# A change to a kernel

A Trainium2 kernel in raw Bass for eight cores. Each change is traced through the code before it is run; then its result is given, and at the end why.

## The inputs

From the reference program:

~~~python
kernel_name = 'mk_recurrent_d1_jaxref_1024_c9a68d'
def setup_inputs(seed: int = 0):
    np.random.seed(seed)
    _w = jnp.asarray
    def _L0_attn_setup():
        import jax, jax.numpy as jnp
        import numpy as np
        B, L, E, H, G, W, D = (2, 4096, 1024, 16, 2, 256, 64)
        def _rope(q, k, sin, cos):
            qe, qo = (q[..., ::2], q[..., 1::2])
            ke, ko = (k[..., ::2], k[..., 1::2])
            q_rot = jnp.concatenate([qe * cos - qo * sin, qe * sin + qo * cos], axis=-1)
            k_rot = jnp.concatenate([ke * cos - ko * sin, ke * sin + ko * cos], axis=-1)
            return (q_rot, k_rot)
        key = jax.random.key(seed)
        ks = jax.random.split(key, 8)
        kv_dim = E // (H // G)
        s = 0.02
        return {'x': jax.random.normal(ks[0], (B, L, E), jnp.float32), 'Wq1': jax.random.normal(ks[1], (E, E), jnp.float32) * s, 'Wq2': jax.random.normal(ks[2], (E, E), jnp.float32) * s, 'Wk1': jax.random.normal(ks[3], (E, kv_dim), jnp.float32) * s, 'Wk2': jax.random.normal(ks[4], (E, kv_dim), jnp.float32) * s, 'Wv': jax.random.normal(ks[5], (E, kv_dim), jnp.float32) * s, 'Wout': jax.random.normal(ks[6], (E, E), jnp.float32) * s, 'bout': jnp.zeros((E,), jnp.float32), 'lq1': jnp.full((D,), 0.1, jnp.float32), 'lk1': jnp.full((D,), 0.1, jnp.float32), 'lq2': jnp.full((D,), -0.1, jnp.float32), 'lk2': jnp.full((D,), -0.1, jnp.float32)}
    _L0_attn_in = _L0_attn_setup()
    def _L0_ffn_setup():
        import jax, jax.numpy as jnp
        import numpy as np
        DIM = 1024
        HIDDEN = 3072
        SCALE = 1.0 / 127.0
        def _dequant(w_int, dtype):
            return w_int.astype(dtype) * jnp.asarray(SCALE, dtype)
        key = jax.random.key(seed)
        k_x, k_g, k_u, k_d = jax.random.split(key, 4)
        x = jax.random.normal(k_x, (4, 2048, DIM), dtype=jnp.float32)
        w_gate = jax.random.randint(k_g, (HIDDEN, DIM), -127, 128, dtype=jnp.int32)
        w_up = jax.random.randint(k_u, (HIDDEN, DIM), -127, 128, dtype=jnp.int32)
        w_down = jax.random.randint(k_d, (DIM, HIDDEN), -127, 128, dtype=jnp.int32)
        return {'x': x, 'w_gate': w_gate, 'w_up': w_up, 'w_down': w_down}
    _L0_ffn_in = _L0_ffn_setup()
    _d = {
        "L0_attn_x": _L0_attn_in["x"],
        "L0_attn_Wq1": _L0_attn_in["Wq1"],
        "L0_attn_Wq2": _L0_attn_in["Wq2"],
        "L0_attn_Wk1": _L0_attn_in["Wk1"],
        "L0_attn_Wk2": _L0_attn_in["Wk2"],
        "L0_attn_Wv": _L0_attn_in["Wv"],
        "L0_attn_Wout": _L0_attn_in["Wout"],
        "L0_attn_bout": _L0_attn_in["bout"],
        "L0_attn_lq1": _L0_attn_in["lq1"],
        "L0_attn_lk1": _L0_attn_in["lk1"],
        "L0_attn_lq2": _L0_attn_in["lq2"],
        "L0_attn_lk2": _L0_attn_in["lk2"],
        "L0_ffn_w_gate": _L0_ffn_in["w_gate"],
        "L0_ffn_w_up": _L0_ffn_in["w_up"],
        "L0_ffn_w_down": _L0_ffn_in["w_down"],
    }
    _x0 = _d["L0_attn_x"]
    _d["L0_attn_x"] = jax.random.normal(jax.random.fold_in(jax.random.key(seed), 1), (2, 16384, 1024), dtype=_x0.dtype)
    del _x0
    return _d
~~~

## The kernel

This version passes the check below. Parts that the changes do not touch are left out, as marked.

~~~python
import numpy as np
from contextlib import ExitStack
import concourse.bass as bass
import concourse.mybir as mybir
from concourse.bass_utils import run_bass_kernel_spmd
F32 = mybir.dt.float32
BF16 = mybir.dt.bfloat16
I32 = mybir.dt.int32
AF = mybir.ActivationFunctionType
ALU = mybir.AluOpType
AX = mybir.AxisListType
B, L, E, H, G, W, D = 2, 16384, 1024, 16, 2, 256, 64
HID = 3072
# ... lines 14 to 16 left out
AW = 2176
ACH = AW // 128
HT = 512
NH = QPC // HT
NGRP = NH // 2
EPS = 1e-5
INV127 = 1.0 / 127.0
C_GATE = 0.5 * INV127
C_DOWN = 0.25 * INV127 ** 3
# ... lines 26 to 43 stand in the diff
NST = SPG * NGRP
NU = 256
NJ = 8 * NH
NEND = NST + 3
NA = 3
NG = 6
NX = 4
UNITS = []
for _s in range(NST):
    _u = sum(map(len, UNITS))
    UNITS.append(list(range(_u, min(_u + (2 if NM <= _s < SPG else 1), NU))))
assert sum(map(len, UNITS)) == NU
STEP_OF = {u: s for s, us in enumerate(UNITS) for u in us}
def _core_tables(qq):
    inv = np.exp(np.arange(0, D, 2, dtype=np.float64) * (-np.log(10000.0) / D))
    pos = (2048 * qq + np.arange(AW, dtype=np.float64))[None, :]
# ... lines 60 to 68 left out
    return (i // NM) * SPG + i % NM
def d_step(dd):
    return (dd // ND) * SPG + NM + dd % ND
def recip_step(v):
    return STEP_OF[2 * v + 1] + 1
def combine_step(u):
    r = recip_step(u // 2)
# ... lines 76 to 88 stand in the diff
    OUT_STEP.append(max(d_step(_j), value_step(8 * (_j // 8) + 7) + 1, OUT_STEP[-1] + 1 if _j else 0))
OUT_AT = {s: j for j, s in enumerate(OUT_STEP)}
assert len(VALUE_AT) == NU // 4 and max(OUT_STEP) < NST
LN_AT = {SPG * g + 45 + 2 * c: 8 * g + c for g in range(NGRP - 1) for c in range(8)}
SHARED = []
for _s in range(NEND):
    SHARED += [("op", OUT_AT[_s])] if _s in OUT_AT else []
    SHARED += [("av", VALUE_AT[_s])] if _s in VALUE_AT else []
TURN = {use: n for n, use in enumerate(SHARED)}
Q_AT = {STEP_OF[16 * (b - 2) + 8] + 2: b for b in range(2, ACH)}
def build_nc():
    nc = bass.Bass("TRN2", target_bir_lowering=False)
    ap = lambda name, shape, dt, kind: nc.dram_tensor(name, shape, dt, kind=kind).ap()
    x_attn = ap("x_attn", [AW, E], F32, "ExternalInput")
    x_ffn = ap("x_ffn", [QPC, E], F32, "ExternalInput")
    x_res = ap("x_res", [NJ * 128, HT], F32, "ExternalInput")
    wk_f = ap("wk_f", [128, 2048], F32, "ExternalInput")
    wv_f = ap("wv_f", [128, 1024], F32, "ExternalInput")
    wq_f = ap("wq_f", [NPS * 128, 2048], F32, "ExternalInput")
# ... lines 108 to 111 left out
    wd_i = ap("wd_i", [8 * 128, HID], I32, "ExternalInput")
    tcos = ap("tcos", [128, AW], F32, "ExternalInput")
    tsin = ap("tsin", [128, AW], F32, "ExternalInput")
# ... lines 115 to 117 left out
    scr_wd = ap("scr_wd", [8 * 128, HID], BF16, "Internal")
    scr_q = ap("scr_q", [ACH, 2, 128, 1024], BF16, "Internal")
    with ExitStack() as ctx:
        sb = lambda n, s, d: ctx.enter_context(nc.sbuf_tensor(n, s, d))
        mksem = lambda n: ctx.enter_context(nc.semaphore(n))
# ... lines 123 to 125 left out
        bcol = sb("bcol", [128, 8], F32)
        lamt = sb("lamt", [128, 8], F32)
        lamc = sb("lamc", [128, 8], F32)
        k_sb = [sb(f"k_sb{i}", [128, AW], BF16) for i in range(2)]
        v_tm = sb("v_tm", [128, ACH, 128], BF16)
        xn_fm = sb("xn_fm", [128, 8, 2 * HT], BF16)
        wgut = [sb(f"wgut{i}", [128, 16, 128], BF16) for i in range(NWB)]
        q_sb = [sb(f"q_sb{i}", [128, 2, 2, 4, 128], BF16) for i in range(2)]
        s_const = mksem("s_const")
        s_iden = mksem("s_iden")
# ... lines 136 to 147 stand in the diff
                    e.dma_start(out=q_sb[b % 2][r0:r0 + 32].rearrange("p i b s t -> p i (b s t)"),
                                in_=scr_q[b, half].rearrange("(i h r) x -> h r i x", i=2, h=2)[hh]
                                ).then_inc(s_qb[b % 2], 16)
        s_lv = mksem("s_lv")
        s_lm = mksem("s_lm")
        s_lr = mksem("s_lr")
        s_lb = mksem("s_lb")
        s_le = mksem("s_le")
        s_lc = mksem("s_lc")
        s_bo = mksem("s_bo")
        s_xa = [mksem(f"s_xa{i}") for i in range(4)]
        s_tab = [mksem(f"s_tab{i}") for i in range(NTB)]
        s_wk = mksem("s_wk")
        s_wks = mksem("s_wks")
        s_wq = [mksem(f"s_wq{i}") for i in range(NPS)]
# ... lines 163 to 170 left out
        s_axv = mksem("s_axv")
        s_pj = mksem("s_pj")
        s_r1 = mksem("s_r1")
        s_r2 = mksem("s_r2")
        s_q1 = mksem("s_q1")
        s_q2 = mksem("s_q2")
        s_pv = mksem("s_pv")
        s_vv = mksem("s_vv")
        with ExitStack() as c1:
# ... lines 180 to 185 stand in the diff
            wk_sb = sb1("wk_sb", [128, 8, 256], BF16)
            wv_sb = sb1("wv_sb", [128, 8, 128], BF16)
            wq_sb = sb1("wq_sb", [128, NPS, 8, 256], BF16)
            cos_sb = [sb1(f"cos_sb{i}", [128, TB[i][1]], F32) for i in range(NTB)]
# ... lines 190 to 196 stand in the diff
            ve = sb1("ve", [128, NCK], F32)
            rstd = sb1("rstd", [128, NCK], F32)
            abias = sb1("abias", [128, NCK], F32)
            lv_sb = sb1("lv_sb", [1, 256], F32)
            dots = sb1("dots", [1, 130], F32)
            bo_sb = sb1("bo_sb", [128, 8], F32)
            ps_e = [ps1(f"ps_e{i}", [128, 512], F32) for i in range(2)]
            ps_o = [ps1(f"ps_o{i}", [128, 512], F32) for i in range(2)]
            ps_x = [ps1(f"ps_x{i}", [128, 8, 128], BF16) for i in range(2)]
            ps_v = ps1("ps_v", [128, 512], F32)
            ps_lam = ps1("ps_lam", [128, 2], F32)
            def chunk_src(i):
                c = ORDER[i]
                if c < ACH:
                    return x_attn[c * 128:(c + 1) * 128, :]
                return x_ffn[(c - ACH) * 128:(c - ACH + 1) * 128, :]
# ... lines 213 to 225 stand in the diff
                    def rsqrt(i):
                        e.wait_ge(s_amv, i + 1)
                        e.tensor_tensor(ve[:, i:i + 1], mvb[:, i, 1:2], epsb[:], ALU.add).then_inc(s_ave, 1)
                        e.wait_ge(s_ave, i + 1)
# ... lines 230 to 267 stand in the diff
                        e.tensor_tensor(d2, cut(rt[2]), cut(rt[3]), ALU.add).then_inc(s_q2, 1)
                @blk.sync
                def _(e):
                    def load_x(i):
                        if i >= 4:
                            e.wait_ge(s_axe, i - 3)
                        e.dma_start(out=xa_f32[i % 4][:], in_=chunk_src(i)).then_inc(s_xa[i % 4], 16)
                    def load_tab(tb):
# ... lines 276 to 292 stand in the diff
                                r0 = g * 64 + half * 32
                                e.dma_start(out=k_sb[br][r0:r0 + 32, t0:t1],
# ... lines 295 to 320 stand in the diff
                        e.wait_ge(s_axe, i + 1)
                        if i >= 2:
                            e.wait_ge(s_axv, i - 1)
                        for k in range(8):
                            ins = e.transpose(ps_x[i % 2][:, k, :], xa_tm[i % 2][:, k * 128:(k + 1) * 128],
# ... lines 326 to 336 stand in the diff
                        for half, ps in ((0, ps_e), (1, ps_o)):
# ... lines 338 to 371 stand in the diff
                @blk.vector
                def _(e):
                    def stats(i):
                        buf = xa_f32[i % 4]
                        e.wait_ge(s_xa[i % 4], 16 * (i // 4 + 1))
                        e.bn_stats(bnb[:, i % 2, 0:6], buf[:, 0:512])
                        e.bn_stats(bnb[:, i % 2, 6:12], buf[:, 512:1024]).then_inc(s_ast, 1)
                        e.wait_ge(s_ast, i + 1)
                        e.bn_aggr(mvb[:, i, :], bnb[:, i % 2, :]).then_inc(s_amv, 1)
                    def shift(i):
# ... lines 382 to 390 stand in the diff
                        if pp >= 1:
                            e.wait_ge(s_q1, pp)
                        cs, sn = cos_sb[tb][:], sin_sb[tb][:]
                        pe, po = ps_e[pp % 2][:, 0:tn], ps_o[pp % 2][:, 0:tn]
                        e.tensor_tensor(rt[0][:, 0:tn], pe, cs, ALU.mult)
                        e.tensor_tensor(rt[1][:, 0:tn], po, sn, ALU.mult).then_inc(s_r1, 1)
                        if pp >= 1:
                            e.wait_ge(s_q2, pp)
                        e.tensor_tensor(rt[2][:, 0:tn], pe, sn, ALU.mult)
                        e.tensor_tensor(rt[3][:, 0:tn], po, cs, ALU.mult).then_inc(s_r2, 1)
# ... lines 401 to 405 left out
                    def evict_x(i):
                        e.wait_ge(s_axt, i + 1)
                        e.tensor_copy(chunk_dst(i), ps_x[i % 2][:]).then_inc(s_axv, 1)
                    for i in range(4):
                        stats(i)
                        if i >= 1:
                            shift(i - 1)
                        if i >= 2:
                            evict_x(i - 2)
                    shift(3)
                    evict_x(2)
# ... lines 417 to 432 stand in the diff
                                            ALU.mult).then_inc(s_lm, 1)
# ... lines 434 to 440 stand in the diff
                            e.wait_ge(s_lc, 1)
                            e.tensor_scalar(lamt[:, 5:6], lamt[:, 4:5], 0.8, None, ALU.add).then_inc(s_lc, 1)
                            e.wait_ge(s_lc, 2)
                            e.tensor_scalar(lamt[:, 6:7], lamt[:, 5:6], 0.1, 0.9,
                                            ALU.max, ALU.min).then_inc(s_lc, 1)
                            e.wait_ge(s_lc, 3)
                            for i in range(4):
                                ins = e.tensor_scalar(lamc[:, 2 * i + 1:2 * i + 2], lamt[:, 6:7], -1.0, None,
                                                      ALU.mult)
                                if i == 3:
                                    ins.then_inc(s_lamc, 1)
                @blk.scalar
                def _(e):
                    def normalise(i):
                        e.wait_ge(s_xa[i % 4], 16 * (i // 4 + 1))
                        e.wait_ge(s_abi, i + 1)
                        if i >= 2:
                            e.wait_ge(s_axt, i - 1)
                        e.activation(xa_tm[i % 2][:], xa_f32[i % 4][:], AF.Identity,
                                     bias=abias[:, i:i + 1], scale=rstd[:, i:i + 1]).then_inc(s_axe, 1)
                    def evict_x(i):
                        e.wait_ge(s_axt, i + 1)
                        e.activation(chunk_dst(i), ps_x[i % 2][:], AF.Identity,
# ... lines 464 to 488 stand in the diff
        s_wo = mksem("s_wo")
        s_x = mksem("s_x")
        s_xw = [mksem(f"s_xw{i}") for i in range(NX)]
        s_out = [mksem(f"s_out{i}") for i in range(NX)]
        s_st = mksem("s_st")
        s_mv = mksem("s_mv")
# ... lines 495 to 517 left out
        with ExitStack() as c2:
# ... lines 519 to 551 left out
            with nc.Block("main") as blk:
                @blk.gpsimd
                def _(e):
# ... lines 555 to 559 left out
                    def rsqrt(c):
                        e.wait_ge(s_mv, c + 1)
                        e.tensor_tensor(ve2[:], mvb2[:, 1:2], epsb[:], ALU.add).then_inc(s_ve, 1)
                        e.wait_ge(s_ve, c + 1)
                        if c >= 1:
                            e.wait_ge(s_xe, c)
                        e.tensor_tensor(rstd2[:], ve2[:], mhalf[:], ALU.pow).then_inc(s_rd, 1)
                    def signs(v):
# ... lines 568 to 570 left out
                        e.tensor_tensor(rl[:, v % 4, :], rz[:, v % 4, :], lamc[:], ALU.mult).then_inc(s_rl, 1)
                    def scale(u):
# ... lines 573 to 575 left out
                        e.tensor_tensor(p4, p4, rl[:, (u // 2) % 4, i:i + 4].unsqueeze(2).to_broadcast([128, 4, 256]),
                                        ALU.mult).then_inc(s_sc, 1)
                    def add_x(j):
                        e.wait_ge(s_pr, j + 1)
                        e.wait_ge(s_xw[j % NX], 16 * (j // NX + 1))
                        e.tensor_tensor(xw[j % NX][:], xw[j % NX][:], g_sb[j % NG][:], ALU.add).then_inc(s_os, 1)
                    for s in range(NEND):
# ... lines 583 to 591 stand in the diff
                                        in_=wout[128 * k:128 * k + 256, :].rearrange("(k p) n -> p k n", p=128)
                                        ).then_inc(s_wo, 16)
                        for v in RECIP_AT.get(s, []):
                            signs(v)
                            scale(2 * v)
                            scale(2 * v + 1)
                        if s - 1 in LN_AT:
                            rsqrt(LN_AT[s - 1])
# ... lines 600 to 602 left out
                def _(e):
# ... lines 604 to 614 left out
                    def load_down(dd):
                        ct = dd % 8
                        if dd < 8:
                            e.wait_ge(s_pd[ct], 16)
                        if dd >= NWD:
                            e.wait_ge(s_ga, d_step(dd - NWD) + 1)
                        e.dma_start(out=wd_sb[dd % NWD][:].rearrange("p k n -> p (k n)"),
                                    in_=scr_wd[ct * 128:(ct + 1) * 128, :]).then_inc(s_wd[dd % NWD], 16)
# ... lines 623 to 626 left out
                    def transpose_d(u):
                        qd, c = divmod(u, 4)
# ... lines 629 to 633 left out
                    def transpose_x(c):
# ... lines 635 to 637 left out
                        e.dma_start_transpose(out=xn_fm[:, :, (c % 8) * 128:(c % 8 + 1) * 128],
                                              in_=xn_tm[:]).then_inc(s_xv, 16)
                    def store(j):
                        e.wait_ge(s_os, j + 1)
                        e.dma_start(out=out[j * 128:(j + 1) * 128, :], in_=xw[j % NX][:]).then_inc(s_out[j % NX], 16)
                    for s in range(NEND):
                        if s < NM and s % 2 == 0:
                            store_tile(s // 2)
# ... lines 646 to 654 stand in the diff
                            load_down((s - 24) // 6)
                        if NM < s <= NST and not is_m(s - 1) and d_index(s - 1) + NWD < ND * NGRP:
                            load_down(d_index(s - 1) + NWD)
                        if s in Q_AT:
                            b = Q_AT[s]
                            e.wait_ge(s_s, 16 * (b - 2) + 8)
# ... lines 661 to 666 left out
                        for u in COMBINE_AT.get(s - 1, []):
# ... lines 668 to 677 left out
                def _(e):
                    def scores(u):
                        t, c = divmod(u, 8)
                        n, qt = divmod(t, 2)
                        b = n + qt
                        if u == 0 or u == 16 * 15:
                            e.wait_ge(s_kc[u // 240], 16 * 8)
# ... lines 685 to 688 left out
                        for p in range(2):
                            for h in range(2):
                                po = 64 * h
                                ins = e.matmul(ps_s[(2 * u + h) % 3][:, p, :],
# ... lines 693 to 695 left out
                                if p == 1 and h == 1:
                                    ins.then_inc(s_s, 1)
                    def bank_free(use):
# ... lines 699 to 701 left out
                        grp, r = divmod(w, 2 * NM + ND)
                        if r >= 2 * NM:
                            e.wait_ge(s_u, d_step(grp * ND + r - 2 * NM) + 1)
                        elif r % 2 == 0:
# ... lines 706 to 708 left out
                    def gate(i):
                        w, hf = divmod(i, 2)
# ... lines 711 to 715 left out
                        elif hf == 0:
                            e.wait_ge(s_w[w % NWB], 16 * ((w - 24) // NWB + 1))
                        bank_free(gate_use(i))
                        for k in range(8):
                            ins = e.matmul(ps_f[gate_use(i) % 3][:], wgut[w % NWB][:, k, :], half_of(xn_fm[:, k, :], hf),
                                           start=(k == 0), stop=(k == 7))
                            if k == 7:
                                ins.then_inc(s_ga, 1)
                    def up(i):
                        w, hf = divmod(i, 2)
                        bank_free(gate_use(i) + 1)
                        for k in range(8):
                            ins = e.matmul(ps_f[(gate_use(i) + 1) % 3][:], wgut[w % NWB][:, 8 + k, :],
                                           half_of(xn_fm[:, k, :], hf), start=(k == 0), stop=(k == 7))
                            if k == 7:
                                ins.then_inc(s_up, 1)
                    def down(dd, part):
                        grp, r = divmod(dd, ND)
                        hf = r // 8
                        if part == 0:
# ... lines 736 to 739 left out
                        elif r == 0:
                            e.wait_ge(s_h, NM * grp + 45)
                        for k in range(12 * part, 12 * part + 12):
# ... lines 743 to 746 left out
                            ins = e.matmul(ps_f[down_use(dd) % 3][:], wd_sb[dd % NWD][:, k, :],
                                           half_of(h_sb[:, k, :], hf), start=(k == 0), stop=(k == 23))
                            if k == 23:
                                ins.then_inc(s_ga, 1)
# ... lines 751 to 755 left out
                    def values(qd):
                        shared_free(("av", qd))
                        ps = ps_m[TURN["av", qd] % 2]
                        n = qd // 4
                        for c in range(4):
                            e.wait_ge(s_dt[c], 16 * (qd + 1))
                        for kb in range(2):
                            for g in range(2):
                                ins = e.matmul(ps[64 * g:64 * g + 64, :].rearrange("p (c t) -> p c t", t=128),
                                               v_tm[:, n + kb, 64 * g:64 * g + 64],
                                               dT_sb[qd % 2][:, :, 2 * g + kb, :],
                                               start=(kb == 0), stop=(kb == 1))
                                if kb == 1 and g == 1:
                                    ins.then_inc(s_av, 1)
                    def project_out(j):
                        hh, ct = divmod(j, 8)
# ... lines 772 to 775 left out
                        for k in range(8):
                            ins = e.matmul(ps_m[TURN["op", j] % 2][:], wout_sb[:, k, ct * 128:(ct + 1) * 128],
                                           a_sb[hh % NA][:, k, :], start=(k == 0), stop=(k == 7))
                            if k == 7:
                                ins.then_inc(s_ow, 1)
                    for s in range(NST):
# ... lines 782 to 796 left out
                        if s in VALUE_AT:
                            values(VALUE_AT[s])
                @blk.vector
                def _(e):
# ... lines 801 to 816 left out
                    def gate_out(j):
                        e.wait_ge(s_ow, j + 1)
                        e.wait_ge(s_u, d_step(j) + 1)
                        if j == 0:
                            e.wait_ge(s_bc, 1)
                        g = g_sb[j % NG][:]
                        e.scalar_tensor_tensor(g, ps_m[TURN["op", j] % 2][:], bcol[:, j % 8:j % 8 + 1], g,
                                               ALU.add, ALU.mult).then_inc(s_pr, 1)
                    def gate_in(s):
                        e.wait_ge(s_th, s + 1)
                        if is_m(s):
# ... lines 828 to 830 left out
                            e.scalar_tensor_tensor(u_sb[i % 2][:], tnh[s % 2][:], 1.0, ps_f[gate_use(i) % 3][:],
                                                   ALU.add, ALU.mult).then_inc(s_u, 1)
                        else:
# ... lines 834 to 836 left out
                            e.scalar_tensor_tensor(g_sb[dd % NG][:], tnh[s % 2][:], 1.0,
                                                   ps_f[down_use(dd) % 3][:], ALU.add, ALU.mult).then_inc(s_u, 1)
                    def hidden(i):
                        e.wait_ge(s_up, i + 1)
                        e.wait_ge(s_u, m_step(i) + 1)
                        e.tensor_tensor(half_of(h_sb[:, i % NM // 2, :], i % 2), ps_f[(gate_use(i) + 1) % 3][:],
                                        u_sb[i % 2][:], ALU.mult).then_inc(s_h, 1)
                    for s in range(NEND):
# ... lines 845 to 849 left out
                        if s - 2 in LN_AT:
                            c = LN_AT[s - 2]
                            e.wait_ge(s_rd, c + 1)
                            e.scalar_tensor_tensor(abias2[:], mvb2[:, 0:1], -1.0, rstd2[:],
                                                   ALU.mult, ALU.mult).then_inc(s_bi, 1)
# ... lines 855 to 858 left out
                        for v in RECIP_AT.get(s, []):
                            recips(v)
                        for u in COMBINE_AT.get(s, []):
# ... lines 862 to 872 left out
                def _(e):
                    def exps(u, h):
# ... lines 875 to 877 left out
                        for p in range(2):
                            i = 2 * h + p
                            zi = 4 * (u % 2) + i
                            ins = e.activation(p_sb[u % 4][:, h, p, :], ps_s[(2 * u + h) % 3][:, p, :], AF.Exp,
                                               bias=negm[:, u % 4, i:i + 1], scale=1.0,
                                               accum_out=zs[:, (u // 2) % 4, zi:zi + 1])
                            if p == 1:
                                ins.then_inc(s_p, 1)
                    def evict_a(qd):
                        t, ch = divmod(qd, 2)
                        hh, tt = divmod(t, 4)
# ... lines 889 to 891 left out
                        e.activation(a_sb[hh % NA][:, 4 * ch:4 * ch + 4, tt * 128:(tt + 1) * 128],
                                     ps_m[TURN["av", qd] % 2][:].rearrange("p (c t) -> p c t", t=128),
                                     AF.Identity, bias=zbias[:], scale=C_DOWN).then_inc(s_ae, 1)
                    def normalise(c):
                        e.wait_ge(s_bi, c + 1)
                        if c >= 1:
                            e.wait_ge(s_xv, 16 * c)
                        e.activation(xn_tm[:], xc[:], AF.Identity,
                                     bias=abias2[:], scale=rstd2[:]).then_inc(s_xe, 1)
                    def tanh(s):
# ... lines 902 to 905 left out
                        e.activation(tnh[s % 2][:], ps_f[use % 3][:], AF.Tanh, bias=zbias[:],
                                     scale=C_GATE if is_m(s) else C_DOWN).then_inc(s_th, 1)
                    for s in range(NST):
# ... lines 909 to 913 left out
                        if s - 2 in LN_AT:
                            normalise(LN_AT[s - 2])
# ... lines 916 to 929 left out
def make_in_maps(x, wq1, wq2, wk1, wk2, wv_, wout_, bout_, lvec, wg, wu, wd):
# ... lines 931 to 937 left out
    wk_f = _k_major(wk, even(range(4)) + odd(range(4)))
    wv_f = _k_major(wv_, list(range(128)))
# ... lines 940 to 942 left out
    for core in range(NCORE):
# ... lines 944 to 947 left out
        in_maps.append(dict(
            x_attn=np.ascontiguousarray(x[b, 2048 * qq:2048 * qq + AW, :]),
            x_ffn=xq, x_res=x_res,
            wq_f=wq_f, wk_f=wk_f, wv_f=wv_f, wout=wout_, bout=bout_,
            lvec=lvec, wgu_i=wgu, wd_i=wdt,
# ... lines 953 to 955 left out
def kernel(L0_attn_x, L0_attn_Wq1, L0_attn_Wq2, L0_attn_Wk1, L0_attn_Wk2,
# ... lines 957 to 968 left out
    res = run_bass_kernel_spmd(nc, in_maps, core_ids=list(range(NCORE)))
# ... lines 970 to 975 left out
~~~

## The check

Each version is built for the chip and then run in the instruction-level simulator with its race detector on. The run must end, and the outputs must be finite and agree with the reference within bounds. A version can fail by a data race, a semaphore race, a deadlock, NaN or inf, wrong values, a read of memory that it has not written, or a refusal by the build. The simulator fills memory that was never written with NaN and refuses most reads of bytes that still belong to an earlier tile. The race detector takes semaphore waits and drains, with what follows from them, as order. Queue order serves between TensorE's matmuls and transposes, except in the row-tile case below; on another engine it does not order a compute instruction's write after an earlier compute instruction's read, whatever the distance. It also counts as data races, when nothing orders them, two engines on one PSUM bank and 32-partition quadrant, reads included; two matmuls from different row tiles of one tiling mode into one bank and quadrant; and two Pool instructions in which different Q7 cores both read or both write the same 16 partitions, the cores being counted from each operand's start partition. A wait on an engine's compute instruction covers its earlier compute instructions. Most reads of SBUF or PSUM bytes last written under another tensor's name are refused, padding included.

## Change 1, to the kernel above

~~~diff
--- before.py
+++ after.py
@@ -26,18 +26,32 @@
 TB = [(0, 512), (512, 512), (1024, 512), (1536, 512), (2048, 128)]
 NTB = len(TB)
 NCK = ACH + 8
-ORDER = [*range(12), 17, 12, 13, 14, 15, 18, 19, 16, 20, 21, 22, 23, 24]
-SLOT = dict(zip(range(4, NCK), [2, 4, 6, 8, 10, 12, 14, 15, 17, 19, 20, 22, 23, 25, 26, 28, 29, 31, 32, 34, 35]))
+NPS = 8
+PAIRS = [(0, p) for p in range(4)] + [(1, p) for p in range(4)]
+PAIRS += [(tb, p) for p in range(4, 9) for tb in (0, 1)]
+PAIRS += [(tb, p) for p in range(9) for tb in (2, 4)]
+PAIRS += [(3, p) for p in range(9)]
+NPP = len(PAIRS)
+IDX = {pair: pp for pp, pair in enumerate(PAIRS)}
+ORDER = [*range(12), 16, 17, 18, 19, 12, 13, 14, 15, 20, 21, 22, 23, 24]
+SLOT = dict(zip(range(4, NCK), [2, 3, 3, 3, 8, 9, 11, 12, 13, 15, 16, 17, 20, 24, 28, 32, 36, 38, 39, 41, 42]))
 NEED = [max(ORDER.index(c) for c in range(t0 // 128, (t0 + tn) // 128)) + 1 for t0, tn in TB]
-NPS = 8
-NPP = 9 * NTB
+VALUES_AT = {16: 0, 18: 1, 34: 2, 36: 4, 44: 3}
+VALUE_ORDER = list(VALUES_AT.values())
+EVICT_V_AFTER = {14: 0, 15: 1, 19: 2, 20: 4}
+STORE_Q_AT = {10: (0, 0), 11: (1, 0), 18: (0, 1), 19: (1, 1), 28: (2, 0), 29: (4, 0), 36: (2, 1), 37: (4, 1), 42: (3, 0)}
+CAST_WD_AT = {6: 0, 10: 1, 14: 2, 19: 3, 25: 4}
 NWB = 3
 NWD = 3
-STATS_AT = {SLOT[i] - 4: i for i in range(5, NCK)}
-SHIFT_AT = {p + 1: i for p, i in STATS_AT.items()}
-XT_AT = {p: i for i, p in SLOT.items()}
-LOADX_AT = {max(SLOT[i] - 8, 0): i for i in range(7, NCK)}
-assert len(LOADX_AT) == NCK - 7
+def by_step(f, items):
+    at = {}
+    for i in items:
+        at.setdefault(f(i), []).append(i)
+    return at
+XT_AT = by_step(lambda i: SLOT[i], range(4, NCK))
+STATS_AT = by_step(lambda i: i - 3 if i < 8 else SLOT[i] - 3, range(4, NCK))
+SHIFT_AT = by_step(lambda i: min(i - 2, 4) if i < 8 else SLOT[i] - 2, range(4, NCK))
+LOADX_AT = by_step(lambda i: SLOT[i - 4] - 1, range(8, NCK))
 NM = 48
 ND = 16
 SPG = NM + ND
@@ -76,13 +90,8 @@
     return r + 2 if u % 2 and not NM <= r + 1 <= SPG + 1 else r + 1
 def value_step(qd):
     return combine_step(4 * qd + 3) + 2
-def by_step(f, n):
-    at = {}
-    for i in range(n):
-        at.setdefault(f(i), []).append(i)
-    return at
-RECIP_AT = by_step(recip_step, NU // 2)
-COMBINE_AT = by_step(combine_step, NU)
+RECIP_AT = by_step(recip_step, range(NU // 2))
+COMBINE_AT = by_step(combine_step, range(NU))
 VALUE_AT = {value_step(qd): qd for qd in range(NU // 4)}
 OUT_STEP = []
 for _j in range(NJ):
@@ -136,12 +145,16 @@
         s_lamc = mksem("s_lamc")
         s_kc = [mksem(f"s_kc{i}") for i in range(2)]
         s_bc = mksem("s_bc")
-        s_qs = [mksem(f"s_qs{i}") for i in range(NTB)]
+        s_qs = [[mksem(f"s_qs{i}{j}") for j in range(2)] for i in range(NTB)]
         s_cv = [mksem(f"s_cv{i}") for i in range(24)]
         s_pd = [mksem(f"s_pd{i}") for i in range(8)]
         s_qb = [mksem(f"s_qb{i}") for i in range(2)]
+        def cast_wd(e, ct):
+            e.dma_start(out=scr_wd[ct * 128:(ct + 1) * 128, :],
+                        in_=wd_i[ct * 128:(ct + 1) * 128, :]).then_inc(s_pd[ct], 16)
         def load_q(e, b):
-            e.wait_ge(s_qs[min(b // 4, NTB - 1)], 16 * 2)
+            for part in range(2):
+                e.wait_ge(s_qs[min(b // 4, NTB - 1)][part], 16 * 2)
             for hh in range(2):
                 for half in range(2):
                     r0 = hh * 64 + half * 32
@@ -180,6 +193,7 @@
             sb1 = lambda n, s, d: c1.enter_context(nc.sbuf_tensor(n, s, d))
             ps1 = lambda n, s, d: c1.enter_context(nc.psum_tensor(n, s, d))
             rst = [[sb1(f"rst{i}{h}", [128, 4, NPS, 128], BF16) for h in range(2)] for i in range(2)]
+            rst += [rst[0], rst[1], [sb1(f"rst4{h}", [128, 1, NPS, 128], BF16) for h in range(2)]]
             kst = [sb1(f"kst{h}", [128, AW], BF16) for h in range(2)]
             ident_sb = sb1("ident_sb", [128, 128], BF16)
             ones1 = sb1("ones1", [1, 128], F32)
@@ -190,7 +204,8 @@
             sin_sb = [sb1(f"sin_sb{i}", [128, TB[i][1]], F32) for i in range(NTB)]
             xa_f32 = [sb1(f"xa_f32_{i}", [128, E], F32) for i in range(4)]
             xa_tm = [sb1(f"xa_tm{i}", [128, E], BF16) for i in range(2)]
-            xna_fm = [sb1(f"xna_fm{i}", [128, 8, 512], BF16) for i in range(2)]
+            xna_fm = [sb1(f"xna_fm{i}", [128, 8, 512], BF16) for i in range(3)]
+            xna_fm += [xna_fm[0], sb1("xna_fm4", [128, 8, 128], BF16)]
             rt = [sb1(f"rt{i}", [128, 512], F32) for i in range(4)]
             bnb = sb1("bnb", [128, 2, 12], F32)
             mvb = sb1("mvb", [128, NCK, 2], F32)
@@ -213,13 +228,12 @@
             def chunk_dst(i):
                 c = ORDER[i]
                 j = c % 4 if c < ACH else c - ACH
-                buf = xna_fm[(c // 4) % 2] if c < ACH else xn_fm
+                buf = xna_fm[c // 4] if c < ACH else xn_fm
                 return buf[:, :, j * 128:j * 128 + 128]
             with nc.Block("proj") as blk:
                 @blk.gpsimd
                 def _(e):
                     e.dma_start(out=ident_sb[:], in_=iden).then_inc(s_iden, 16)
-                    e.dma_start(out=wk_sb[:].rearrange("p k n -> p (k n)"), in_=wk_f).then_inc(s_wk, 16)
                     def load_wq(t):
                         e.dma_start(out=wq_sb[:, t].rearrange("p k n -> p (k n)"),
                                     in_=wq_f[t * 128:(t + 1) * 128, :]).then_inc(s_wq[t], 16)
@@ -230,38 +244,40 @@
                         e.tensor_tensor(rstd[:, i:i + 1], ve[:, i:i + 1], mhalf[:],
                                         ALU.pow).then_inc(s_ars, 1)
                     e.wait_ge(s_const, 1)
-                    for i in range(5):
-                        rsqrt(i)
-                        if i in (1, 3, 4):
-                            load_wq(i // 2 if i < 4 else 2)
-                    e.wait_ge(s_bo, 16)
-                    e.tensor_scalar(bcol[:], bo_sb[:], C_DOWN, None, ALU.mult).then_inc(s_bc, 1)
+                    rsqrt(0)
+                    e.dma_start(out=wk_sb[:].rearrange("p k n -> p (k n)"), in_=wk_f).then_inc(s_wk, 16)
+                    rsqrt(1)
+                    rsqrt(2)
+                    load_wq(0)
+                    rsqrt(3)
+                    load_wq(1)
                     for pp in range(NPP):
-                        tb, p = divmod(pp, 9)
+                        tb, p = PAIRS[pp]
                         t0, tn = TB[tb]
-                        if pp in STATS_AT:
-                            rsqrt(STATS_AT[pp])
-                        if pp < NPS - 3:
-                            load_wq(pp + 3)
+                        for i in STATS_AT.get(pp, []):
+                            rsqrt(i)
+                        if pp % 2 == 0 and pp // 2 + 2 < NPS:
+                            load_wq(pp // 2 + 2)
                         if pp == 5:
                             e.dma_start(out=wv_sb[:].rearrange("p k n -> p (k n)"), in_=wv_f).then_inc(s_wv, 16)
-                        if 10 <= pp < 34 and pp % 3 == 1:
-                            ct = (pp - 10) // 3
-                            e.dma_start(out=scr_wd[ct * 128:(ct + 1) * 128, :],
-                                        in_=wd_i[ct * 128:(ct + 1) * 128, :]).then_inc(s_pd[ct], 16)
-                        if pp in (27, 30, 33):
-                            m = (pp - 27) // 3
+                        if pp == 9:
+                            e.wait_ge(s_bo, 16)
+                            e.tensor_scalar(bcol[:], bo_sb[:], C_DOWN, None, ALU.mult).then_inc(s_bc, 1)
+                        if pp in CAST_WD_AT:
+                            cast_wd(e, CAST_WD_AT[pp])
+                        if pp in (39, 41, 43):
+                            m = (pp - 39) // 2
                             e.dma_start(out=wgut[m][:].rearrange("p k n -> p (k n)"),
                                         in_=wgu_i[m * 128:(m + 1) * 128, :]).then_inc(s_cv[m], 16)
                         if p == 0:
                             d1, d2 = kst[0][:, t0:t0 + tn], kst[1][:, t0:t0 + tn]
                             cut = lambda a: a[:, 0:tn]
                         else:
-                            d1 = rst[tb % 2][0][:, 0:tn // 128, p - 1, :]
-                            d2 = rst[tb % 2][1][:, 0:tn // 128, p - 1, :]
+                            d1 = rst[tb][0][:, 0:tn // 128, p - 1, :]
+                            d2 = rst[tb][1][:, 0:tn // 128, p - 1, :]
                             cut = lambda a: a[:, 0:tn].rearrange("p (j t) -> p j t", t=128)
-                            if p == 1 and tb >= 2:
-                                e.wait_ge(s_qs[tb - 2], 16 * 2)
+                            if tb in (2, 3) and p % 4 == 1:
+                                e.wait_ge(s_qs[tb - 2][p // 4], 16 * 2)
                         e.wait_ge(s_r1, pp + 1)
                         e.tensor_tensor(d1, cut(rt[0]), cut(rt[1]), ALU.subtract).then_inc(s_q1, 1)
                         e.wait_ge(s_r2, pp + 1)
@@ -276,17 +292,17 @@
                         t0, tn = TB[tb]
                         e.dma_start(out=cos_sb[tb][:], in_=tcos[:, t0:t0 + tn]).then_inc(s_tab[tb], 16)
                         e.dma_start(out=sin_sb[tb][:], in_=tsin[:, t0:t0 + tn]).then_inc(s_tab[tb], 16)
-                    def store_q(tb):
+                    def store_q(tb, part):
                         b0, n = TB[tb][0] // 128, TB[tb][1] // 128
-                        e.wait_ge(s_q1, 9 * tb + 9)
-                        e.wait_ge(s_q2, 9 * tb + 9)
+                        e.wait_ge(s_q1, IDX[tb, 4 * part + 4] + 1)
+                        e.wait_ge(s_q2, IDX[tb, 4 * part + 4] + 1)
                         for half in range(2):
-                            e.dma_start(out=scr_q[b0:b0 + n, half].rearrange("j r x -> r j x"),
-                                        in_=rst[tb % 2][half][:, 0:n].rearrange("r j a t -> r j (a t)")
-                                        ).then_inc(s_qs[tb], 16)
+                            e.dma_start(out=scr_q[b0:b0 + n, half].rearrange("j r (a t) -> r j a t", t=128)
+                                        [:, :, 4 * part:4 * part + 4],
+                                        in_=rst[tb][half][:, 0:n, 4 * part:4 * part + 4, :]).then_inc(s_qs[tb][part], 16)
                     def copy_k(part, t0, t1, last):
-                        e.wait_ge(s_q1, 9 * last + 1)
-                        e.wait_ge(s_q2, 9 * last + 1)
+                        e.wait_ge(s_q1, last + 1)
+                        e.wait_ge(s_q2, last + 1)
                         for half in range(2):
                             for i in range(4):
                                 br, g = divmod(i, 2)
@@ -295,26 +311,31 @@
                                             in_=kst[half][32 * i:32 * i + 32, t0:t1]).then_inc(s_kc[part], 16)
                     for i in range(4):
                         load_x(i)
-                        if i == 1:
-                            load_tab(0)
+                    load_tab(0)
+                    for i in range(4, 8):
+                        load_x(i)
+                    load_tab(1)
                     e.dma_start(out=bo_sb[:], in_=bout).then_inc(s_bo, 16)
                     e.dma_start(out=lv_sb[:], in_=lvec).then_inc(s_lv, 16)
-                    for i in range(4, 7):
-                        load_x(i)
                     for pp in range(NPP):
-                        if pp in LOADX_AT:
-                            load_x(LOADX_AT[pp])
-                        if pp in (4, 11, 17, 18):
-                            load_tab({4: 1, 11: 2, 17: 3, 18: 4}[pp])
-                        if pp % 9 == 2 and pp >= 9:
-                            store_q(pp // 9 - 1)
-                        if pp == 16:
+                        for i in LOADX_AT.get(pp, []):
+                            load_x(i)
+                        if pp in (9, 11, 22):
+                            load_tab({9: 2, 11: 4, 22: 3}[pp])
+                        if pp in STORE_Q_AT:
+                            store_q(*STORE_Q_AT[pp])
+                        if pp == 21:
+                            copy_k(0, 0, 1536, IDX[2, 0])
+                        if pp == 23:
                             for b in range(2):
                                 load_q(e, b)
-                        if pp == 31:
-                            copy_k(0, 0, 2048, 3)
-                    copy_k(1, 2048, AW, 4)
-                    store_q(NTB - 1)
+                        if pp == 39:
+                            copy_k(1, 1536, AW, IDX[3, 0])
+                    for i in range(2):
+                        e.wait_ge(s_kc[i], 16 * 8)
+                        for tb in (2, 4):
+                            e.wait_ge(s_qs[tb][i], 16 * 2)
+                    store_q(3, 1)
                 @blk.tensor
                 def _(e):
                     def transposes(i):
@@ -326,11 +347,15 @@
                                               ident_sb[:])
                             if k == 7:
                                 ins.then_inc(s_axt, 1)
-                    def pair(tb, p):
-                        pp = 9 * tb + p
+                    def pair(pp):
+                        tb, p = PAIRS[pp]
                         tn = TB[tb][1]
-                        if tb == 0:
-                            e.wait_ge(s_wks if p == 0 else s_wq[p - 1], 1 if p == 0 else 16)
+                        if p == 0:
+                            e.wait_ge(s_axv, NEED[tb])
+                        if pp == 0:
+                            e.wait_ge(s_wks, 1)
+                        elif tb == 0:
+                            e.wait_ge(s_wq[p - 1], 16)
                         if pp >= 2:
                             e.wait_ge(s_r1, pp - 1)
                             e.wait_ge(s_r2, pp - 1)
@@ -338,34 +363,34 @@
                             for k in range(8):
                                 w = wk_sb[:, k, half * 128:half * 128 + 128] if p == 0 else \
                                     wq_sb[:, p - 1, k, half * 128:half * 128 + 128]
-                                ins = e.matmul(ps[pp % 2][:, 0:tn], w, xna_fm[tb % 2][:, k, 0:tn],
+                                ins = e.matmul(ps[pp % 2][:, 0:tn], w, xna_fm[tb][:, k, 0:tn],
                                                start=(k == 0), stop=(k == 7))
                                 if half == 1 and k == 7:
                                     ins.then_inc(s_pj, 1)
                     def values(tb):
-                        if tb == 0:
+                        vi = VALUE_ORDER.index(tb)
+                        if vi == 0:
                             e.wait_ge(s_wv, 16)
                         else:
-                            e.wait_ge(s_vv, tb)
+                            e.wait_ge(s_vv, vi)
                         nj = TB[tb][1] // 128
                         for j in range(nj):
                             for k in range(8):
                                 ins = e.matmul(ps_v[:, j * 128:(j + 1) * 128],
-                                               xna_fm[tb % 2][:, k, j * 128:(j + 1) * 128], wv_sb[:, k, :],
+                                               xna_fm[tb][:, k, j * 128:(j + 1) * 128], wv_sb[:, k, :],
                                                start=(k == 0), stop=(k == 7))
                                 if j == nj - 1 and k == 7:
                                     ins.then_inc(s_pv, 1)
                     e.wait_ge(s_iden, 16)
                     for i in range(4):
                         transposes(i)
-                    for tb in range(NTB):
-                        e.wait_ge(s_axv, NEED[tb])
-                        for p in range(9):
-                            pair(tb, p)
-                            if 9 * tb + p in XT_AT:
-                                transposes(XT_AT[9 * tb + p])
-                        values(tb)
-                        if tb == 0:
+                    for pp in range(NPP):
+                        pair(pp)
+                        for i in XT_AT.get(pp, []):
+                            transposes(i)
+                        if pp in VALUES_AT:
+                            values(VALUES_AT[pp])
+                        if pp == 16:
                             e.wait_ge(s_lr, 1)
                             e.matmul(ps_lam[:], ones1[:], dots[:, 128:130],
                                      start=True, stop=True).then_inc(s_lb, 1)
@@ -382,9 +407,9 @@
                         e.wait_ge(s_ars, i + 1)
                         e.scalar_tensor_tensor(abias[:, i:i + 1], mvb[:, i, 0:1], -1.0, rstd[:, i:i + 1],
                                                ALU.mult, ALU.mult).then_inc(s_abi, 1)
-                    def rope(tb, p):
-                        pp = 9 * tb + p
-                        t0, tn = TB[tb]
+                    def rope(pp):
+                        tb, p = PAIRS[pp]
+                        tn = TB[tb][1]
                         e.wait_ge(s_pj, pp + 1)
                         if p == 0:
                             e.wait_ge(s_tab[tb], 16 * 2)
@@ -417,16 +442,13 @@
                     e.wait_ge(s_wk, 16)
                     e.tensor_scalar(wk_sb[:], wk_sb[:], 0.125, None, ALU.mult).then_inc(s_wks, 1)
                     evict_x(3)
-                    stats(4)
-                    shift(4)
                     for pp in range(NPP):
-                        tb, p = divmod(pp, 9)
-                        if pp in STATS_AT:
-                            stats(STATS_AT[pp])
-                        if pp in SHIFT_AT:
-                            shift(SHIFT_AT[pp])
-                        rope(tb, p)
-                        if pp == 2:
+                        for i in STATS_AT.get(pp, []):
+                            stats(i)
+                        for i in SHIFT_AT.get(pp, []):
+                            shift(i)
+                        rope(pp)
+                        if pp == 7:
                             e.wait_ge(s_lv, 16)
                             e.tensor_tensor(dots[:, 0:64], lv_sb[:, 0:64], lv_sb[:, 64:128], ALU.mult)
                             e.tensor_tensor(dots[:, 64:128], lv_sb[:, 128:192], lv_sb[:, 192:256],
@@ -434,7 +456,7 @@
                             e.wait_ge(s_lm, 1)
                             e.tensor_reduce(dots[:, 128:129], dots[:, 0:64], AX.X, ALU.add)
                             e.tensor_reduce(dots[:, 129:130], dots[:, 64:128], AX.X, ALU.add).then_inc(s_lr, 1)
-                        if pp == 18:
+                        if pp == 22:
                             e.wait_ge(s_le, 1)
                             e.tensor_tensor(lamt[:, 4:5], lamt[:, 2:3], lamt[:, 3:4],
                                             ALU.subtract).then_inc(s_lc, 1)
@@ -464,25 +486,24 @@
                                      bias=zbias[:], scale=1.0).then_inc(s_axv, 1)
                     def evict_v(tb):
                         b0, n = TB[tb][0] // 128, TB[tb][1] // 128
-                        e.wait_ge(s_pv, tb + 1)
+                        e.wait_ge(s_pv, VALUE_ORDER.index(tb) + 1)
                         e.activation(v_tm[:, b0:b0 + n, :].rearrange("p j d -> p (j d)"),
                                      ps_v[:, 0:n * 128], AF.Identity, bias=zbias[:], scale=1.0).then_inc(s_vv, 1)
                     e.wait_ge(s_const, 1)
-                    for i in range(5):
-                        normalise(i)
-                    for pp in range(NPP):
-                        tb, p = divmod(pp, 9)
-                        if pp in SHIFT_AT:
-                            normalise(SHIFT_AT[pp])
-                        if pp - 1 in XT_AT:
-                            evict_x(XT_AT[pp - 1])
-                        if p == 1 and tb >= 1:
-                            evict_v(tb - 1)
-                        if pp == 11:
+                    for i in range(NCK + 1):
+                        if i < NCK:
+                            normalise(i)
+                        if i - 1 >= 4 and i != 8:
+                            evict_x(i - 1)
+                        if i == 7:
+                            evict_x(7)
+                        if i - 1 in EVICT_V_AFTER:
+                            evict_v(EVICT_V_AFTER[i - 1])
+                        if i - 1 == 14:
                             e.wait_ge(s_lb, 1)
                             e.activation(lamt[:, 2:4], ps_lam[:], AF.Exp,
                                          bias=zbias[:], scale=1.0).then_inc(s_le, 1)
-                    evict_v(NTB - 1)
+                    evict_v(3)
         s_w = [mksem(f"s_w{i}") for i in range(NWB)]
         s_cs = [mksem(f"s_cs{i}") for i in range(NWB)]
         s_wd = [mksem(f"s_wd{i}") for i in range(NWD)]
@@ -583,9 +604,10 @@
                         if s < NM and s % 2 == 0 and NWB <= s // 2 + 2 < 24:
                             cast_tile(s // 2 + 2)
                         if s == 9:
-                            e.wait_ge(s_qs[NTB - 1], 16 * 2)
                             for i in range(2):
-                                e.wait_ge(s_kc[i], 16 * 8)
+                                e.wait_ge(s_qs[3][i], 16 * 2)
+                        if s in (3, 5, 7):
+                            cast_wd(e, 5 + (s - 3) // 2)
                         if s in (11, 17, 23, 29):
                             k = (s - 11) // 3
                             e.dma_start(out=wout_sb[:, k:k + 2, :],
@@ -646,9 +668,8 @@
                         if is_m(s) and s % 2 == 0 and 24 <= m_index(s) // 2 + 2 < 24 * NGRP:
                             load_tile(m_index(s) // 2 + 2)
                         if s == 14:
-                            e.wait_ge(s_qs[NTB - 1], 16 * 2)
                             for i in range(2):
-                                e.wait_ge(s_kc[i], 16 * 8)
+                                e.wait_ge(s_qs[3][i], 16 * 2)
                             for j in range(NX):
                                 load_xw(j)
                         if s in (24, 30, 36):
~~~

### Trace

1. The diff, in order.
 - Tables: `PAIRS` replaces tb-major order. New `ORDER`, `SLOT`, `VALUES_AT`, `EVICT_V_AFTER`, `STORE_Q_AT`, `CAST_WD_AT`; the step maps become lists.
 - `by_step` moves up and takes an iterable.
 - `s_qs` becomes `[tb][part]`; new `cast_wd`; `load_q` waits for both parts.
 - `rst` gets aliases for tb 2, 3 and a small buffer for 4. `xna_fm` gets a third buffer, an alias at 3 and `xna_fm4`.
 - Pool: prologue, `load_wq`, `bcol`, casts, `rst` waits.
 - Sync: loads, tables, half stores, `copy_k` split at 1536, new tail waits.
 - Tensor: `pair(pp)`, `values` by `VALUE_ORDER`, `ps_lam` at 16.
 - Vector and scalar: list loops, a chunk-driven scalar loop.
 - Main: casts 5 to 7 at s = 3, 5, 7; the waits at 9 and 14 name `s_qs[3]`.

2. Indices. `PAIRS` has 8 + 10 + 18 + 9 = 45 entries. (0,0..3) are 0..3, (1,0..3) are 4..7, (0,4) is 8, (0,8) 16, (1,8) 17, (2,p) 18+2p, (4,p) 19+2p, (3,p) 36+p. `ORDER` has 12+4+4+5 = 25 entries and `SLOT` 21, for i = 4..24. `NEED` is 4, 8, 12, 20, 13.

3. SBUF space. Persistent: `k_sb` 8704, `v_tm` 4352, `xn_fm` 16384, `wgut` 12288, `q_sb` 8192, three small tensors 96, sum 50016 B. Proj before: `rst` 32768, `kst` 8704, `ident_sb` and `ones1` 768, `wk_sb` 4096, `wv_sb` 2048, `wq_sb` 32768, tables 17408, `xa_f32` 16384, `xa_tm` 4096, `xna_fm` 16384, `rt` 8192, small ones about 2304, sum 145920. Growth: 8192 + 2048 + 2·2048 = 14336. Total 210272 B. The Trainium skill's SBUF page gives about 208 KiB usable, 212992 B. About 2700 B remain for the three hidden declaration lines 123 to 125, which by their place hold the constants. It fits, narrowly.

4. Is buffer 0 overwritten while tb 0 is read? Chunks 12..15 are i = 16..19, with `SLOT` 20, 24, 28, 32, and land in `xna_fm[3]`, which is `xna_fm[0]`. Its last tb 0 reads are pair 16 and `values(0)` at pp 16. `evict_x(16)` waits `s_axt` ≥ 17, from transposes queued after pair 20; that wait covers the earlier matmuls. Pair 36 waits `s_axv` ≥ 20, through chunk index 19. Pair 18 waits 12 and pair 19 waits 13 (chunk 16 is index 12). Closed.

5. `s_axv` is raised by Vector for i < 4 and by Scalar after. Can chunk 4's increment stand for chunk 3's? Pair 0 waits `NEED[0]` = 4 before `transposes(4)` is queued, and `evict_x(4)` waits `s_axt` ≥ 5. All four Vector increments come first. Closed.

6. Early deadlock check. Vector: pp 1 stats 4; pp 2 stats 5, shift 4; pp 3 stats 6, shift 5; pp 4 stats 7, shift 6, 7. Pool runs `rsqrt` 4, 5, 6, 7 at pp 1..4, each needing only ropes of earlier steps. Tensor: transposes 4 after pair 2; 5, 6, 7 after pair 3. Transposes 7 need `s_axe` 8 and `s_axv` 6. Scalar runs normalise 6, evict 5, normalise 7, evict 6, evict 7, so both values arrive first. Pair 4 then gets `s_axv` 8. At i = 8 the `i != 8` test avoids evicting 7 twice.

7. Middle trips. Stats and `rsqrt` sit at SLOT−3, shift at SLOT−2, transposes after pair SLOT. `evict_x(i-1)` follows `normalise(i)`. i = 16: evict 15 follows normalise 16, whose shift is at Vector pp 18, after rope 17; pair 17 is queued before that. At i = 15 Scalar waits `s_pv` ≥ 1 and `s_lb`; both come at tensor pp 16, after transposes 14, and `s_lr` came at Vector pp 7. `values(1)` at pp 18 waits `s_vv` ≥ 1. i = 20: normalise 20 needs shift at Vector pp 34, then evict 19; pair 36 needs only ropes through 34. `evict_v(2)` follows `values(2)` at 34; `values(4)` at 36 waits `s_vv` 3. Normalise 21 needs shift at pp 36, after rope 35.

8. Last trips. Transposes 24 at pp 42 have shift at Vector pp 40; at i = 25 evict 24 runs, then `evict_v(3)` waits `s_pv` 5 from pp 44. Loads: x8 at Sync 1 after normalise 4, for stats at pp 5; x12 at 7 after normalise 8, for stats at 10; x20 at 19 after normalise 16, for 33; x24 at 35 after normalise 20, for 39. No cycle appears. Each load's `s_axe` wait also follows the stats of the old occupant through shift.

9. `rst` reuse. `store_q(0,0)` waits q1, q2 ≥ 9 (pair (0,4) is 8), covering a = 0..3. Pool at (2,1), pp 20, waits `s_qs[0][0]` 32; (2,5), pp 28, waits `s_qs[0][1]`, stored at Sync 18. (3,1) and (3,5) wait on tb 1's parts. Both halves' DMAs are counted, each with a full 16. Shapes: both sides of the store are [128, n, 4, 128]; in tb 4, n = 1. Closed.

10. Weights. Pair p of tb 0 waits `s_wq[p-1]`, and each (1,p) comes after (0,p). `load_wq` issues 2..7 at Pool pp 0, 2, 4, 6, 8, 10, before need at 3, 8, 10, 12, 14, 16. Tables 2, 4, 3 load at 9, 11, 22, ahead of ropes 18, 19, 36, and have separate buffers. `bcol` waits `s_bo`; lambda work at pp 22 waits `s_le`.

11. Keys. Part 0 now ends at 1536, yet main's `scores` waits `s_kc[1]` only at u = 240. A unit with n = 11 (u = 176) uses key block 12, columns from 1536. Is that read ordered? Sync's proj tail waits `s_kc[i]` ≥ 128 for both parts. The end of a Block likely orders the engines. The new tail wait, then, orders the copies before any main instruction. `copy_k(0)` waits q1 ≥ 19 (tb 0, 1, 2) and `copy_k(1)` q1 ≥ 37 (tb 3, 4). Closed.

12. DMAs left in flight into main. Only tb 3's stores may still read `rst[1]`: parts of 0 were awaited in `load_q`, of 1 by Pool, of 2, 4 and `s_kc` in the tail. `rst[1]` keeps its offset, 16 to 32 KiB into the phase, since `rst4` is declared after it. The c2 declarations are left out. The old code left `s_qs[3]` unawaited at the block end on those same bytes and guarded late writes at s = 9 and 14; `wout_sb` (16 KiB, Pool from s = 11), `xw` (8 KiB) and `wd_sb` (18 KiB, Sync) follow those waits and together would span the old in-flight range of 41472 B. The new waits name the right semaphores.

13. `cast_wd` 0..4 in proj and 5..7 in main give every `s_pd[ct]` 16, and `load_down` waits on each. `wgut` casts stay three, unused before. `load_q` waits both parts per tb, so `scr_q` is fully written. PSUM: 2+2+2+1+1 = 8 banks, unchanged; `ps_v` reuse is held by `s_vv`.

14. Weighing. No fault was found. The riskiest new access is the score read of key columns from 1536 before u = 240, closed by the tail's `e.wait_ge(s_kc[i], 16 * 8)`. What remains is the thin space margin and the hidden c2 layout. The forecast is a pass.

Verdict before the run: it passes the check (chance of passing: 86 in 100).

### Result

The version passed the check. It also gave the right result on a Trainium2 chip.

## Why change 1 passed

A near version deadlocked:

~~~text
DeadlockException: Deadlock detected!
simulate(): machine quiescent with 5 timeline(s) still parked — deadlock:
  Core 0: ACT waits for DVE, DVE waits for PE, PE waits for ACT.
  Core 0: ACT is stuck at I-2270 (EventSemaphore, just before kernel.py:481): s_abi (Sem181) is 8 and must be >= 9. DVE I-1829 (TensorScalarPtr, kernel.py:408) would add 1, but comes 26 instructions after I-1803, where DVE is stuck; 16 more instructions would add to it.
[cut]
~~~

From that version to this one:

~~~diff
--- before.py
+++ after.py
@@ -494,6 +494,8 @@
                         if i < NCK:
                             normalise(i)
-                        if i - 1 >= 4:
+                        if i - 1 >= 4 and i != 8:
                             evict_x(i - 1)
+                        if i == 7:
+                            evict_x(7)
                         if i - 1 in EVICT_V_AFTER:
                             evict_v(EVICT_V_AFTER[i - 1])
~~~

The easiest place to break is the hand-over from time block 0 to time block 1. `PAIRS[4]` is (1, 0), so `pair(4)` runs `e.wait_ge(s_axv, NEED[tb])` with `NEED[1]` = 8. The eighth `s_axv` increment comes from `evict_x(7)` on Scalar.

`normalise(8)` waits for `s_abi` ≥ 9, which is raised by `shift(8)`. Vector issues that at pp = `SLOT[8]` - 2 = 6, after `rope(4)`, and `rope(4)` waits for `pair(4)`. The eviction of 7 must therefore stand before `normalise(8)` on Scalar. The added `if i == 7:` with `evict_x(7)` puts it there, and `i != 8` keeps it from running twice. `evict_x(7)` needs only the transposes of 7, which follow `pair(3)`.

The near version evicted 7 only after `normalise(8)`. Its message says that ACT is stuck with `s_abi` at 8, needing 9, that I-1829 on DVE would add 1, and that DVE waits for PE and PE for ACT. The DVE and PE waits are cut from the message. They are likely `s_pj` in `rope(4)` and `s_axv` in `pair(4)`.

The deciding rule comes from the code and the message: each engine meets its waits in its own program order, so an increment queued behind a wait that depends on it never comes.

The trace in hindsight. The forecast was right. Step 6 decided it: it followed normalise 7, evict 6 and evict 7 on Scalar, and found that "Pair 4 then gets `s_axv` 8". It did not work out that evicting 7 after normalise 8 would close a cycle; the near run shows that.

The totals in steps 2, 3, 8 and 9 recount as stated.

Step 3 left open the hidden declarations, and the result settles that the kernel fits. Step 11 took the order at the end of a Block as likely, and step 12 guessed at the hidden c2 layout. The pass shows no race reported there, without proving either account.

To carry over. When projection work is reordered across time blocks and an engine's loop pairs `normalise(i)` with `evict_x(i-1)`, check at each block's first pair that the last eviction it waits for is queued before any normalise whose shift comes after that pair's rope.
